# A change to a kernel

A Trainium2 kernel in Tile. Each change is traced through the code before it is run; then its result is given, and at the end why.

## The inputs

From the reference program:

~~~python
kernel_name = 'mk_conv_preact_d4_conv_nchw48_dd09d2'
~~~

The reference program's inputs, by name, type and shape:

~~~text
x: float32 [4, 48, 256, 256]
L0_conv_qkv_w: float32 [144, 48, 1, 1]
L0_conv_dw_w: float32 [144, 1, 3, 3]
L0_conv_proj_w: float32 [48, 48, 1, 1]
L0_conv_temperature: float32 [1, 1, 1]
L1_conv_W1: float32 [48, 16]
L1_conv_b1: float32 [16]
L1_conv_gamma: float32 [8]
L1_conv_beta: float32 [8]
L1_conv_dw_w: float32 [8, 1, 3, 3]
L1_conv_dw_b: float32 [8]
L1_conv_pw_w: float32 [8, 8, 1, 1]
L1_conv_pw_b: float32 [8]
L1_conv_W2: float32 [8, 48]
L1_conv_b2: float32 [48]
L2_conv_down_w: float32 [48, 48, 5]
L2_conv_down_b: float32 [48]
L2_conv_right_w: float32 [48, 48, 5]
L2_conv_right_b: float32 [48]
L2_conv_left_w: float32 [48, 48, 5]
L2_conv_left_b: float32 [48]
L3_conv_down_w: float32 [48, 48, 5]
L3_conv_down_b: float32 [48]
L3_conv_right_w: float32 [48, 48, 5]
L3_conv_right_b: float32 [48]
L3_conv_left_w: float32 [48, 48, 5]
L3_conv_left_b: float32 [48]
~~~

## The kernel

This version passes the check below. Parts that the changes do not touch are left out, as marked.

~~~python
from contextlib import ExitStack
import numpy as np
import concourse.bass as bass
import concourse.tile as tile
from concourse import mybir
from concourse._compat import with_exitstack
F32 = mybir.dt.float32
AF = mybir.ActivationFunctionType
ALU = mybir.AluOpType
AX = mybir.AxisListType
PSUM = bass.MemoryType.PSUM
DRAM = bass.MemoryType.DRAM
B, C, H, W = 4, 48, 256, 256
G = 16
P = 96
# ... lines 16 to 21 stand in the diff
GN_EPS = 1e-5
LN_EPS = 1e-5
def _constants():
    i = np.arange(128)
    p = np.arange(P)
    group = lambda x: (x % C) // 3
    parts = {
        "ident": np.eye(128),
        "mean6": np.pad((group(p)[:, None] == group(p)[None]) / 6.0, ((0, 32), (0, 0))),
        "mean8": (i[:, None] // F == i[None] // F) / float(F),
        "ones": np.ones((128, 128)),
        "half": np.pad((p[:, None] // C == np.arange(2)[None]).astype(float), ((0, 32), (0, 0))),
        "part": np.stack(
            [i < C, (i >= C) & (i < P), i >= P, (i < 16) | (i >= 112), (i >= 16) & (i < 112)], 1
        ).astype(float),
        "sel": np.pad((np.arange(C)[:, None] == np.arange(3 * 128)[None] % C).astype(float), ((0, 80), (0, 0))),
        "avg24": np.concatenate(
            [(group(128 * m + i)[:, None] == group(np.arange(C))[None]) / 24.0 for m in range(3)], 1
        ),
        "of_group": np.pad((p[:, None] == 3 * np.arange(G)[None]).astype(float), ((0, 32), (0, 0))),
    }
    at, n = {}, 0
    for k, v in parts.items():
        at[k] = (n, n + v.shape[1])
        n += v.shape[1]
    return at, np.ascontiguousarray(np.concatenate(list(parts.values()), 1).astype(np.float32))
class Coefs:
    def __init__(self, nc, pool, at, cst):
        self.nc, self.at = nc, at
        self.t = pool.tile([128, cst.shape[1]], F32, tag="cst", name="cst")
        nc.sync.dma_start(self.t, cst)
        self.eps = pool.tile([128, 1], F32, tag="eps", name="eps")
        nc.gpsimd.memset(self.eps, GN_EPS)
    def __getitem__(self, key):
# ... lines 56 to 67 stand in the diff
            pg = psum.tile([P, 1], F32, tag="small", name="pg")
            nc.tensor.matmul(pg, lhsT=self[mean, P], rhs=mv[:, 0:1], start=True, stop=True)
            nc.vector.tensor_copy(m, pg)
            nc.vector.tensor_sub(d, mv[:, 0:1], m)
            nc.vector.tensor_mul(d, d, d)
            nc.vector.tensor_add(d, d, mv[:, 1:2])
        def stds():
            pv = psum.tile([P, 1], F32, tag="small", name="pv")
            nc.tensor.matmul(pv, lhsT=self[mean, P], rhs=d, start=True, stop=True)
            nc.scalar.activation(s, pv, AF.Sqrt, bias=self.eps[:P])
            nc.vector.reciprocal(out[:, 0:1], s)
            nc.vector.scalar_tensor_tensor(out[:, 1:2], m, -1.0, out[:, 0:1], ALU.mult, ALU.mult)
        return [means, stds]
def ahead(items, load, work):
    items = list(items)
    loaded = load(items[0])
    for i, item in enumerate(items):
        now = loaded
        if i + 1 < len(items):
# ... lines 87 to 111 stand in the diff
        for h in range(2):
            p0 = h * HW // 2 + i * n_st
            nc.sync.dma_start(t[h * C : (h + 1) * C], x[b * C : (b + 1) * C, p0 : p0 + n_st])
        def add():
            for c in range(4):
                nc.vector.bn_stats(stat[b][:, i * 4 + c, :], t[:, c * 512 : (c + 1) * 512])
# ... lines 118 to 124 stand in the diff
    nc.sync.dma_start(wqk_sb, wqk)
    wd = wp.tile([P, 3, 3, P], F32, tag="wd", name="wd")
# ... lines 127 to 152 stand in the diff
    wv_sb = wp.tile([C, 2 * 128], F32, tag="wv", name="wv_sb")
    nc.sync.dma_start(wv_sb, wv)
    dwv_sb = wp.tile([C, 9], F32, tag="dwv", name="dwv_sb")
    nc.sync.dma_start(dwv_sb, dwv)
    proj_sb = wp.tile([C, C], F32, tag="proj", name="proj_sb")
# ... lines 158 to 270 stand in the diff
        def keep_tap(tx):
            nc.vector.tensor_copy(pj[:, tx], held["out"])
        def ring_rows():
            out = small([128, 4, P], "prow")
            for s in range(2):
                for q in range(2):
                    for tx in range(3):
                        nc.tensor.matmul(
                            out[:, 2 * s + q, :],
                            lhsT=ends[:, s, 128 * q + tx : 128 * q + tx + 128],
                            rhs=(w0[:, tx, 2], w1[:, tx, 0])[s],
                            start=tx == 0,
                            stop=tx == 2,
                        )
            held["out"] = out
        def ring_cols():
            out = small([128, 4, P], "pcol")
            for s, tx in enumerate((2, 0)):
                at, up = cols[:, s, 1:129], cols[:, s, 0:128]
                for i, todo in enumerate(
                    (((at, wc[:, s, 0]), (up, w1[:, tx, 0])), ((up, wc[:, s, 1]), (at, w0[:, tx, 2])))
                ):
                    for j, (lhsT, rhs) in enumerate(todo):
                        nc.tensor.matmul(out[:, 2 * s + i, :], lhsT=lhsT, rhs=rhs, start=j == 0, stop=j == 1)
            held["out"] = out
        def ring_ends():
            out = small([1, 4, P], "pend")
            for s, tx in enumerate((2, 0)):
                for i, rhs in enumerate((wc[:, s, 1], w1[:, tx, 0])):
                    nc.tensor.matmul(out[:, 2 * s + i, :], lhsT=cols[:, s, 128:129], rhs=rhs, start=True, stop=True)
            held["out"] = out
        ring = []
        def keep_ring(n):
            pos = one.tile([n, 4, P], F32, tag=f"pos{len(ring)}", name="pos")
            neg = one.tile([n, 4, P], F32, tag=f"neg{len(ring)}", name="neg")
            nc.vector.tensor_copy(pos, held["out"])
            nc.vector.tensor_scalar_mul(neg, pos, -1.0)
            ring.append((pos, neg))
        def total():
# ... lines 310 to 316 stand in the diff
            for i, (lhsT, rhs) in enumerate(todo):
                nc.tensor.matmul(out, lhsT=lhsT, rhs=rhs, start=i == 0, stop=i == len(todo) - 1)
            held["out"] = out
        def diagonal():
            g = held["g"] = one.tile([P, P], F32, tag="gs", name="gs")
            nc.vector.tensor_copy(g, held["out"])
            dg = held["dg"] = one.tile([P, P], F32, tag="dg", name="dg")
            nc.vector.tensor_mul(dg, g, k["ident", P][:, :P])
        def norms():
            held["out"] = small([C, P], "pr")
            nc.tensor.matmul(held["out"], lhsT=k["ones", P][:, :C], rhs=held["dg"], start=True, stop=True)
        def soft():
            norm = one.tile([C, P], F32, tag="norm", name="norm")
            nc.vector.tensor_scalar_max(norm, held["out"], 1e-24)
            nc.scalar.activation(norm, norm, AF.Sqrt)
            nc.vector.reciprocal(norm, norm)
            qn = one.tile([C, C], F32, tag="qn", name="qn")
            nc.vector.tensor_mul(qn, norm[:, 0:C], k["ident", C][:, :C])
            rq = one.tile([C, 1], F32, tag="rq", name="rq")
            nc.vector.reduce_sum(rq, qn, axis=AX.X)
            lg = held["lg"] = one.tile([C, C], F32, tag="lg", name="lg")
            nc.vector.tensor_mul(lg, held["g"][:C, C:P], norm[:, C:P])
            nc.vector.tensor_scalar(lg, lg, rq, temp_sb, ALU.mult, ALU.mult)
            mx = one.tile([C, 1], F32, tag="mx", name="mx")
            nc.vector.reduce_max(mx, lg, axis=AX.X)
            nc.vector.tensor_scalar_mul(mx, mx, -1.0)
            nc.scalar.activation(lg, lg, AF.Exp, bias=mx)
            den = one.tile([C, 1], F32, tag="den", name="den")
            nc.vector.reduce_sum(den, lg, axis=AX.X)
            nc.vector.reciprocal(den, den)
            nc.vector.tensor_scalar_mul(lg, lg, den)
        def project():
            held["out"] = small([C, C], "pproj")
            nc.tensor.matmul(held["out"], lhsT=held["lg"], rhs=proj_sb, start=True, stop=True)
        def keep_project():
            pa = held["pa"] = one.tile([C, 9, C], F32, tag="pa", name="pa")
            for t in range(9):
                nc.vector.tensor_scalar_mul(pa[:, t, :], held["out"], dwv_sb[:, t : t + 1])
        def taps(i):
            out = small([128, 3, 3, C], "pw")
# ... lines 357 to 359 left out
        def weights(i):
            py = one.tile([128, 3, 3, C], F32, tag="py", name="py")
            nc.vector.tensor_copy(py, held["out"])
            w = yp.tile([128, 3, 2, C], F32, tag=f"wy{b}_{i}", name=f"wy{b}_{i}")
            part = k["part", 128]
            def put(o, dy, which, more=False):
                at = part[:, which : which + 1]
                if more:
                    nc.vector.scalar_tensor_tensor(w[:, :, o], py[:, dy], at, w[:, :, o], ALU.mult, ALU.add)
                else:
                    nc.vector.tensor_scalar_mul(w[:, :, o], py[:, dy], at)
            if i == 0:
                put(0, 1, 0)
                put(0, 2, 1, True)
                put(0, 0, 2, True)
                put(1, 0, 0)
                put(1, 1, 1, True)
            else:
                put(0, 0, 3)
                put(1, 2, 4)
            wy[b, i] = w
        pieces = []
        for tx in range(3):
            pieces += [lambda tx=tx: by_tap(tx), lambda tx=tx: keep_tap(tx)]
        for make, n in ((ring_rows, 128), (ring_cols, 128), (ring_ends, 1)):
            pieces += [make, lambda n=n: keep_ring(n)]
        pieces += [total, diagonal, norms, soft, project, keep_project]
# ... lines 387 to 398 stand in the diff
        g1.append(yp.tile([128, 2], F32, tag=f"g1_{b}", name="g1"))
        g2.append(yp.tile([128, 2], F32, tag=f"g2_{b}", name="g2"))
        g = coef[b]
        nc.sync.dma_start(g1[b][0:P], g)
        nc.sync.dma_start(g1[b][P:128], g[0:32])
        nc.sync.dma_start(g2[b][0:16], g[32:C])
        nc.sync.dma_start(g2[b][16:112], g)
        nc.sync.dma_start(g2[b][112:128], g[32:C])
    def load(it):
        b, n = it
        t = big.tile([128, 12, W], F32, tag="even", name="t", bufs=2)
        nc.sync.dma_start(t.rearrange("p m w -> p (m w)"), xc[b, n])
        return t[:, :M], t[:, M:]
    def norm(v, t, g, zero):
        nc.gpsimd.memset(v[:, :, 0:1], 0.0)
        nc.gpsimd.memset(v[:, :, W + 1 : W + 2], 0.0)
        nc.scalar.activation(v[:, :, 1 : W + 1], t, AF.Identity, bias=g[:, 1:2], scale=g[:, 0:1])
        for lo, hi, r in zero:
            nc.gpsimd.memset(v[lo:hi, r], 0.0)
    def normed(it, ts):
        b, n = it
        x1n = big.tile([128, M, W + 2], F32, tag="x1n", name="x1n")
        x2n = big.tile([128, 4, W + 2], F32, tag="x2n", name="x2n")
        norm(x1n, ts[0], g1[b], [(P, 128, 0)] if n == 0 else [])
        norm(
            x2n,
            ts[1],
            g2[b],
            [(0, 16, 0)] if n == 0 else [(64, 112, 3)] if n == NB - 1 else [],
        )
        return x1n, x2n
    items = [(b, n) for b in range(B) for n in range(NB)]
    ahead_ = {0: load(items[0])}
    ready = {0: normed(items[0], ahead_[0])}
    stats = {}
    ends = []
    unwritten = []
    def block(u):
        b, n = items[u]
        if n == 0:
            stats[b] = small_p.tile([P, NB * 4, 6], F32, tag="st", name="st")
        held = {}
        def full(c):
            if c == 0:
                if u + 1 < len(items):
                    ahead_[u + 1] = load(items[u + 1])
                while unwritten:
                    unwritten.pop(0)()
                held["ps"] = {}
                held["w"] = [wy[b, i].rearrange("p x r o -> p x (r o)") for i in range(2)]
            ps = (banks if c % 2 else spare).tile([P, 2, W], F32, tag="bank", name="py")
            held["ps"][c] = ps
            x1n = ready[u][0]
            for dx in range(3):
                nc.tensor.matmul(
                    ps, lhsT=held["w"][0][:, dx], rhs=x1n[:, 2 * c : 2 * c + 2, dx : dx + W], start=dx == 0, stop=False
                )
        def rest(q):
            x2n = ready[u][1]
            for dx in range(3):
                for s in range(2):
                    here = slice(64 * s, 64 * s + 64)
                    nc.tensor.matmul(
                        held["ps"][q + 2 * s],
                        lhsT=held["w"][1][here, dx],
                        rhs=x2n[here, 2 * q : 2 * q + 2, dx : dx + W],
# ... lines 465 to 467 left out
            if q == 0:
                held["y"] = big.tile([P, M, W], F32, tag="y", name="y", bufs=2)
# ... lines 470 to 472 left out
            for c in (q, q + 2):
                part = held["y"][:, 2 * c : 2 * c + 2, :]
                nc.vector.tensor_add(part, held["ps"][c], t1[:P, 2 * c : 2 * c + 2, :])
# ... lines 476 to 485 left out
            if n == NB - 1:
                mv = small_p.tile([P, 2], F32, tag="mv", name="mv")
# ... lines 488 to 491 left out
        for piece in block(u):
# ... lines 493 to 498 left out
    todo = [(u, q) for u in range(NB, len(items)) for q in range(2)]
# ... lines 500 to 512 left out
        for piece in tick(t, conv, not todo):
            piece()
def gated_layer(ctx, tc, banks, p_small, x1, x2r, w1, w2, dw, ends, pw, cols, b2, k, coef1, coef2):
    nc = tc.nc
    wp = ctx.enter_context(tc.tile_pool(name="t_w", bufs=1))
    tok = ctx.enter_context(tc.tile_pool(name="t_tok", bufs=1))
    feat = ctx.enter_context(tc.tile_pool(name="t_feat", bufs=2))
    res = ctx.enter_context(tc.tile_pool(name="t_res", bufs=1))
    NJ = H // (2 * R)
    T = W // 4
    CH = 2 * W
    NI = 6
    items = [(b, j) for b in range(B) for j in range(NJ)]
    quarter = [(0, 0), (1, 1), (3, 2), (4, 3), (1, 0), (2, 1), (4, 2), (5, 3)]
    w1_sb = wp.tile([128, 2, 8, 32], F32, tag="w1", name="w1_sb")
# ... lines 528 to 532 left out
    ends_sb = wp.tile([80, 128], F32, tag="ends", name="ends_sb")
# ... lines 534 to 536 left out
    col = wp.tile([128, 6], F32, tag="cols", name="col")
# ... lines 538 to 542 left out
    NN = 4
    n_sb = [wp.tile([128, 2, W + 2], F32, tag=f"n{i}", name=f"n{i}") for i in range(NN)]
    near = [wp.tile([2 * F, 2, W + 2], F32, tag=f"near{i}", name=f"near{i}") for i in range(NN)]
    shifted = [wp.tile([80, 2, W], F32, tag=f"nears{i}", name=f"nears{i}") for i in range(2)]
# ... lines 547 to 556 left out
    for half in range(2):
        ps = p_small.tile([128, 1], F32, tag="small", name="pcsum")
        project(ps, half, lambda t: k["ones", 128][:, 0:1])
        nc.vector.tensor_copy(csum[:, half : half + 1], ps)
    scale, bias = {}, {}
    def strips(b):
        got = []
        for c in range(2):
            spread = feat.tile([P, G], F32, tag="spread", name="spread")
            nc.vector.tensor_scalar_mul(spread, k["of_group", P], coef1[b][:, c : c + 1])
            ps = p_small.tile([128, G], F32, tag="small", name="pstrip")
# ... lines 568 to 571 left out
        scale[b] = got[0]
        bias[b] = feat.tile([128, 2, G], F32, tag="bias", name="bias")
        for half in range(2):
# ... lines 575 to 577 left out
    toks, pairs, xts = {}, {}, {}
    h1s, h2s, ds, sqs, gs, xrs, ys, yrs, stats = {}, {}, {}, {}, {}, {}, {}, {}, {}
    def load(c):
        b, j = items[c]
        t = toks[c] = tok.tile([128, R, 4 * C], F32, tag="tok", name="tok")
        flat = x1[b].rearrange("c n -> (c n)")[j * 2 * R * W * C : (j + 1) * 2 * R * W * C]
        src = flat.rearrange("(k r t n) -> k t r n", k=2, r=R, t=T)
        for kk in range(2):
            nc.sync.dma_start(t[kk * T : (kk + 1) * T], src[kk])
    def relay(c):
        m = pairs[c] = tok.tile([128, 4, R, C], F32, tag="pairs", name="pairs")
# ... lines 589 to 591 left out
    def transposed(c, i):
        m = pairs[c].rearrange("p q r e -> p q (r e)")
        pt = banks.tile([128, 4, 128], F32, tag="bank", name="ptok")
        for q in range(4):
            nc.tensor.transpose(pt[:, q, :], m[:, q, 128 * i : 128 * i + 128], k["ident", 128])
        xt = feat.tile([128, CH], F32, tag="xt", name="xt", bufs=NI)
        xts[c, i] = xt
        if i % 2:
            nc.scalar.copy(xt, pt.rearrange("p q n -> p (q n)"))
        else:
            nc.vector.tensor_copy(xt, pt.rearrange("p q n -> p (q n)"))
    by_token = lambda t: t.rearrange("p (q k t) -> p k q t", q=4, k=2)
    def hidden(c, half):
        b, j = items[c]
        ph = banks.tile([128, CH], F32, tag="bank", name="ph")
        project(ph, half, lambda t: xts[c, t])
        h = feat.tile([128, CH], F32, tag=f"hid{half}", name="h")
        for kk in range(2):
            g = 2 * j + kk
            nc.scalar.activation(
# ... lines 612 to 614 left out
                bias=bias[b][:, half, g : g + 1],
                scale=scale[b][:, g : g + 1],
# ... lines 617 to 623 left out
    def centered(c):
        pm = banks.tile([128, CH], F32, tag="bank", name="pm")
        h2 = h2s.pop(c)
        nc.tensor.matmul(pm, lhsT=k["mean8", 128], rhs=h2, start=True, stop=True)
        d = ds[c] = feat.tile([128, CH], F32, tag="d", name="d")
        nc.vector.tensor_sub(d, h2, pm)
        sq = sqs[c] = feat.tile([128, CH], F32, tag="sq", name="sq", bufs=1)
        nc.gpsimd.tensor_mul(sq, d, d)
    def normed(c):
        b, j = items[c]
        pv = banks.tile([128, CH], F32, tag="bank", name="pvar")
        nc.tensor.matmul(pv, lhsT=k["mean8", 128], rhs=sqs.pop(c), start=True, stop=True)
        v = feat.tile([128, CH], F32, tag="v", name="v", bufs=1)
        nc.scalar.activation(v, pv, AF.Sqrt, bias=eps)
# ... lines 638 to 641 left out
        nc.scalar.activation(
# ... lines 643 to 645 left out
            bias=col[:, 3:4],
            scale=col[:, 2:3],
        )
        here, a, z = near[c % NN], slice(0, F), slice(F, 2 * F)
        top, last = n[0:F], n[128 - F : 128]
# ... lines 651 to 663 left out
    def gate(c):
        n = n_sb[c % NN]
        psp = banks.tile([128, 2, W], F32, tag="bank", name="psp")
# ... lines 667 to 669 left out
        pch = banks.tile([128, 2, W], F32, tag="bank", name="pch")
        nc.tensor.matmul(pch, lhsT=pw_sb, rhs=n[:, :, 1 : W + 1], start=True, stop=True)
        flat = lambda t: t.rearrange("p k w -> p (k w)")
        sp = feat.tile([128, CH], F32, tag="sp", name="sp")
        nc.scalar.activation(sp, flat(psp), AF.Identity, bias=col[:, 4:5])
# ... lines 675 to 677 left out
    def load_x(c, ip):
# ... lines 679 to 682 left out
        src = x1[b].rearrange("c (h w) -> c h w", w=W)[:, 2 * j * R : 2 * (j + 1) * R, :]
        src = src.rearrange("c (q i r) w -> i r c q w", i=2, r=2)
# ... lines 685 to 688 left out
        nc.scalar.activation(t, t, AF.Identity, bias=b2_sb)
    def output(c, ip, alone):
# ... lines 691 to 697 left out
        ps = []
        for q in range(4):
            p = banks.tile([P, 2, W], F32, tag="bank", name="pout")
            here = slice(32 * q, 32 * q + 32)
# ... lines 702 to 724 left out
        def write():
            for r in range(2):
                here = slice(r * C, (r + 1) * C)
# ... lines 728 to 732 left out
    after = []
    unwritten = []
    def finish(c, ip):
        b, j = items[c]
        flat = ys.pop((c, ip)).rearrange("p i a w -> p (i a w)")
        for i in range(4):
            nc.vector.bn_stats(stats[b][:, j * 8 + 4 * ip + i, :], flat[:, i * 512 : (i + 1) * 512])
        if ip and j == NJ - 1:
            mv = feat.tile([P, 2], F32, tag="mv1", name="mv1")
            nc.vector.bn_aggr(mv, stats.pop(b).rearrange("p a b -> p (a b)"))
            after.extend(k.group_norm_pieces(feat, p_small, mv, "mean6", coef2[b]))
    def tick(c, conv, alone):
        n, old = len(items), c - 2
        now, was, new = 0 <= c < n, 0 <= old < n, c + 1 < n
        def first():
# ... lines 748 to 759 left out
        def last():
# ... lines 761 to 806 left out
    got = []
    for pos in range(NPOS):
        lo = pos * C
# ... lines 810 to 815 left out
def scans(ctx, tc, x2r, out, wts, biases, dram, k, coef2, spare):
    nc = tc.nc
    pool = lambda name, bufs, **how: ctx.enter_context(
        tc.tile_pool(name=name, bufs=bufs, reuse_waits="tile", **how)
    )
    RING, SLOT, BIG = 3 * NPOS * 128, 4096, 3 * 4096
    big = [pool("c_big0", 1)]
    wp = pool("c_w", 2)
    work = pool("c_work", 1)
# ... lines 825 to 828 left out
    small = pool("c_ps", 1, space=PSUM)
    psum = pool("c_psum", 1, space=PSUM)
    pieces = pieces_of_lines()
    chunk = lambda m: slice(128 * m, 128 * m + 128)
    NBK = 8
# ... lines 834 to 843 left out
    for layer in range(2):
        b_sb.append(work.tile([128, 3, 3], F32, tag=f"b{layer}", name=f"b{layer}"))
# ... lines 846 to 854 left out
    def step(w, bias, old, new, inp, then=()):
        ps = [spare.tile([128, 512], F32, tag="bank", name="ps")[:, :128] for _ in range(2)]
        ps.append(psum.tile([128, 512], F32, tag="bank", name="ps")[:, :128])
        for n, (m, q) in enumerate(ORDER):
            here, there = slice(0, 128), slice(0, 128)
            if (m, q) == (0, 2):
                here, there = slice(B, 128), slice(0, 128 - B)
            if (m, q) == (2, 0):
                here, there = slice(0, 128 - B), slice(B, 128)
            first = n in (0, 2, 6)
            last = n in (4, 5, 8)
# ... lines 866 to 876 left out
        for piece in then:
            pin(piece())
    def spread(coefs, name):
        ps = small.tile([128, 3, 2 * B], F32, tag="small", name="pspread")
# ... lines 881 to 904 left out
    coefs = spread(coef2[:C].rearrange("p b s -> p (b s)"), "spread0")
    for layer in range(2):
        bias = b_sb[layer]
# ... lines 908 to 911 left out
        Rd = [dram.tile([128, RING], F32, tag=f"R{layer}_{a}", name="R") for a in range(32)]
        flat = lambda t: t.rearrange("p i m n -> p (i m n)")
        KEEP = 5
        def norms(t, x, al):
            got = []
            for m in range(3):
                for b in range(B):
                    def piece(m=m, b=b):
                        g = coefs[:, m, b]
                        dst = t[:, :, m].rearrange("p i (n g b) -> p i n g b", n=NBK, b=B)[:, :, :, :, b]
                        if layer == 0:
                            src = x.rearrange("p (m b i n a g) -> p m b i n a g", m=3, b=B, i=NPOS, n=NBK, a=4)
                            src = src[:, m, b, :, :, al]
                        else:
                            src = x.rearrange("p (m i n b g a) -> p m i n b g a", m=3, i=NPOS, n=NBK, g=4, b=B)
                            src = src[:, m, :, :, b, :, al]
# ... lines 928 to 931 left out
        def copy_rows(x, J):
            def pieces_of(m):
                got = {}
                def one(b):
                    if b == 0:
                        got["t"] = slot_of.take("xr")
                    src = x.rearrange("p (m b i a g) -> p m b i g a", m=3, b=B, a=4, g=4)[:, m, b]
# ... lines 939 to 949 left out
        D = {}
        D[0] = ring_tile("d")
        for piece in norms(D[0][0], xin, 0):
# ... lines 953 to 955 left out
        for a in range(32):
# ... lines 957 to 968 left out
            todo = []
            if a + 1 < 32:
                D[a + 1] = ring_tile("d")
                todo = norms(D[a + 1][0], xin if al < 3 else xnext[0], (al + 1) % 4)
# ... lines 973 to 989 left out
        last = work.tile([128, 3, 128], F32, tag="last", name="last")
# ... lines 991 to 1055 left out
        ready = {}
        R = {}
# ... lines 1058 to 1062 left out
        R[0] = ring_tile("r")
# ... lines 1064 to 1127 left out
        for t_ in reversed(range(32)):
            n, gl = t_ // 4, t_ % 4
            t, h = R.pop(t_)
            for j in reversed(range(NPOS)):
# ... lines 1132 to 1134 left out
                then = [stats.pop(0)] if stats else []
# ... lines 1136 to 1144 left out
                if layer == 1 and wl < NPOS and (wl % 2 == 0 or wc < 2):
                    to = 1 if wc < 2 else 2
                    for m in range(3):
                        here = slice(512 * wl, 512 * (wl + to))
                        nc.sync.dma_start(out[n, chunk(m), here], s[m][:, here])
# ... lines 1150 to 1152 left out
                if layer == 0 and wl % 16 == 0:
                    half = wl // 16
                    for m in range(3):
                        for b in range(B):
                            def stat(m=m, b=b, s=s, at=2 * n + half, half=half):
                                v = s[m].rearrange("p (q b e) -> p q b e", b=B, e=16)[:, :, b]
                                return nc.vector.bn_stats(parts[:, m, b, at, :], v[:, :, 8 * half : 8 * half + 8])
                            stats.append(stat)
                    if half == 0:
                        if n > 0:
                            write_Y(s, n, 0, 512)
                            written.append(n)
                        done.append(hs)
            give(h)
            look_ahead()
            while ring_of.free and min(R, default=t_) > 0:
                new = min(R, default=t_) - 1
                R[new] = ring_tile("r")
                nc.sync.dma_start(flat(R[new][0]), Rd[new])
        for f in stats:
            f()
        if layer == 0:
# ... lines 1175 to 1180 left out
            mv = work.tile([128, 3, B, 2], F32, tag="mv", name="mv")
            for m in range(3):
                for b in range(B):
                    nc.vector.bn_aggr(mv[:, m, b], parts[:, m, b].rearrange("p a b -> p (a b)"))
            mean = work.tile([C, 2 * B], F32, tag="mean", name="mean")
            av = k["avg24", 128].rearrange("p (m c) -> p m c", m=3)
            def average(src, dst, cols):
                ps = small.tile([C, B], F32, tag="small", name="pavg")
                for m in range(3):
                    nc.tensor.matmul(ps, lhsT=av[:, m], rhs=src[:, m], start=m == 0, stop=m == 2)
                return ps
            gc = work.tile([C, B, 2], F32, tag="gc", name="gc")
            nc.vector.tensor_copy(mean[:, :B], average(mv[:, :, :, 0], None, B))
            ps = small.tile([128, 3, B], F32, tag="small", name="pmean")
            for m in range(3):
                nc.tensor.matmul(ps[:, m], lhsT=k["sel", C][:, chunk(m)], rhs=mean[:, :B], start=True, stop=True)
            dev = work.tile([128, 3, B], F32, tag="dev", name="dev")
            nc.vector.tensor_sub(dev, mv[:, :, :, 0], ps)
            nc.vector.tensor_mul(dev, dev, dev)
            nc.vector.tensor_add(dev, dev, mv[:, :, :, 1])
            nc.scalar.activation(mean[:, B:], average(dev, None, B), AF.Sqrt, bias=k.eps[:C])
            nc.vector.reciprocal(gc[:, :, 0], mean[:, B:])
            nc.vector.scalar_tensor_tensor(gc[:, :, 1], mean[:, :B], -1.0, gc[:, :, 0], ALU.mult, ALU.mult)
            coefs = spread(gc.rearrange("p b s -> p (b s)"), "spread1")
@with_exitstack
def program(ctx, tc, a, out, at):
    nc = tc.nc
    const = ctx.enter_context(tc.tile_pool(name="const", bufs=1))
    dram = ctx.enter_context(tc.tile_pool(name="dram", bufs=1, space=DRAM))
    k = Coefs(nc, const, at, a["cst"])
    coefs = [
        [const.tile([P, 2], F32, tag=f"coef{layer}_{b}", name=f"coef{layer}_{b}") for b in range(B)]
        for layer in range(2)
    ]
    coef2 = const.tile([P, B, 2], F32, tag="coef2", name="coef2")
    spare = ctx.enter_context(tc.tile_pool(name="spare", bufs=2, space=PSUM))
    x1 = [dram.tile([C, HW], F32, tag=f"x1_{b}", name=f"x1_{b}") for b in range(B)]
    x2r = [dram.tile([8 * C, 8, 1024], F32, tag=f"x2r_{b}", name=f"x2r_{b}") for b in range(B)]
    def gated(ctx, tc, banks, p_small):
        names = ("w1", "w2", "dw", "ends", "pw", "cols", "b2")
# ... lines 1221 to 1227 stand in the diff
    for i in range(n):
        out[i, :, i, :] = m
    return out.reshape(n * m.shape[0], n * m.shape[1])
def _layout(v):
    v = {name: np.asarray(x) for name, x in v.items()}
    a = {"x": v["x"].reshape(B * C, HW)}
    xp = np.pad(v["x"], ((0, 0), (0, 0), (1, 1), (0, 0)))
    xc = np.zeros((B, NB, 128, 12, W), v["x"].dtype)
    for n in range(NB):
        every = lambda c, h, m: xp[:, c, h + 1 : h + 2 * m : 2]
        h0, t = n * R, xc[:, n]
        t[:, 0:C, 0:8] = every(slice(0, C), h0, 8)
        t[:, C:P, 0:8] = every(slice(0, C), h0 + 1, 8)
        t[:, P:128, 0:8] = every(slice(0, 32), h0 - 1, 8)
        for s, (before, past) in enumerate((((0, 16), (16, 64)), ((112, 128), (64, 112)))):
# ... lines 1243 to 1248 stand in the diff
    a["dwqk"] = dw[: 2 * C].reshape(2 * C, 3, 3).transpose(2, 1, 0).reshape(9, 2 * C)
    c = np.arange(C)
    a["wv"] = qkv[2 * C :][:, np.concatenate([c, c, c[:32], c[32:], c, c, c[32:]])]
    a["dwv"] = dw[2 * C :]
    a["projT"] = v["L0_conv_proj_w"].reshape(C, C).T
    a["temp"] = v["L0_conv_temperature"].reshape(1)
    W1, W2 = v["L1_conv_W1"], v["L1_conv_W2"]
    w1 = np.zeros((6 * 128, 2, 4, 4, F), W1.dtype)
    for r in range(R):
        w1[r * C : (r + 1) * C, :, r // 4, r % 4, :] = W1.reshape(C, 2, F)
    w1 = w1.reshape(6, 128, 2, 4, 32)
    quarter = [(0, 0), (1, 1), (3, 2), (4, 3), (1, 0), (2, 1), (4, 2), (5, 3)]
    a["w1"] = np.stack([w1[t, :, :, q, :] for t, q in quarter], 2)
    w2 = np.zeros((4, 2, 2, F, 2, 2, C), W2.dtype)
    tap = v["L1_conv_dw_w"].reshape(F, 3, 3)
    dw1 = np.zeros((R, F, 3, R, F), tap.dtype)
    near = np.zeros((80, R, F), tap.dtype)
    f = np.arange(F)
# ... lines 1267 to 1269 left out
    for r in range(R):
        for dy in range(3):
            if 0 <= r + dy - 1 < R:
                for dx in range(3):
                    dw1[r + dy - 1, f, dx, r, f] = tap[:, dy, dx]
    for dx in range(3):
        near[32 * dx + f, 0, f] = tap[:, 0, dx]
        near[32 * dx + F + f, R - 1, f] = tap[:, 2, dx]
    a["w2"] = w2.reshape(128, 2, P)
    a["dw"] = dw1.reshape(128, 3, 128)
    a["ends"] = near.reshape(80, 128)
    a["pw"] = _block_diag(v["L1_conv_pw_w"].reshape(F, F).T, G)
    one = np.stack(
# ... lines 1283 to 1292 left out
    a["cols"] = np.concatenate([one] * R, 0)
    a["b2"] = np.concatenate([v["L1_conv_b2"]] * 2).reshape(P, 1)
    f = np.arange(3 * 128)
    line = np.repeat(np.arange(3) * NPOS, 3 * 128) - NPOS + np.tile(f // C, 3)
    for layer in (2, 3):
        ws, bs = [], []
        for way in ("down", "right", "left"):
# ... lines 1300 to 1302 left out
            full = np.where(near, w[(f % C)[None], np.tile(f % C, 3)[:, None], np.clip(t, 0, 4)], 0)
            full = full.reshape(3, 3, 128, 3, 128)
            group = {(0, 2): 0, (2, 0): 2}
            ws.append(np.stack([full[group.get((m, q), 1), q, :, m] for m, q in ORDER], 1).reshape(128, 9 * 128))
            bs.append(np.tile(v[f"L{layer}_conv_{way}_b"], NPOS).reshape(3, 128).T)
        a[f"c{layer}w"] = np.stack(ws, 0).astype(np.float32)
        a[f"c{layer}b"] = np.stack(bs, 1).reshape(128, 9)
    return {name: np.ascontiguousarray(x) for name, x in a.items()}
def _in_order(out):
    out = out.reshape(8, NPOS, C, NPOS, 8, B, 4, 4)
    return np.ascontiguousarray(out.transpose(5, 2, 4, 7, 1, 0, 6, 3)).reshape(B, C, H, W)
def kernel(**inputs):
# ... lines 1315 to 1317 left out
    at, arrays["cst"] = _constants()
# ... lines 1319 to 1328 left out
~~~

## The check

Each version is built for the chip and then run in the instruction-level simulator with its race detector on. The run must end, and the outputs must be finite and agree with the reference within bounds. A version can fail by a data race, a semaphore race, a deadlock, NaN or inf, wrong values, a read of memory that it has not written, or a refusal by the build. The simulator fills memory that was never written with NaN and refuses most reads of bytes that still belong to an earlier tile. Tile gives a tile its slot at its first write; tiles of one tag take their slots in the order in which the code first writes them, while other ready work may be reordered; a deadlock over slots is found when the kernel is built.

## Change 1, to the kernel above

~~~diff
--- before.py
+++ after.py
@@ -16,6 +16,9 @@
 HW = H * W
 R = 16
 NB = H // R
+PH, PW = 16, 32
+HALO = PW + 4
+NPT = 4
 F = 8
 NPOS = 8
 ORDER = [(0, 0), (0, 1), (1, 1), (1, 0), (0, 2), (1, 2), (2, 1), (2, 0), (2, 2)]
@@ -56,12 +59,13 @@
         name, n = key
         lo, hi = self.at[name]
         return self.t[:n, lo:hi]
-    def group_norm(self, work, psum, mv, mean, out):
-        for piece in self.group_norm_pieces(work, psum, mv, mean, out):
+    def group_norm(self, work, psum, mv, mean, out, m):
+        for piece in self.group_norm_pieces(work, psum, mv, mean, out, m):
             piece()
-    def group_norm_pieces(self, work, psum, mv, mean, out, name=""):
+    def group_norm_pieces(self, work, psum, mv, mean, out, m=None, name=""):
         nc = self.nc
-        m = work.tile([P, 1], F32, tag=f"gn_m{name}", name="gn_m")
+        if m is None:
+            m = work.tile([P, 1], F32, tag=f"gn_m{name}", name="gn_m")
         d = work.tile([P, 1], F32, tag=f"gn_d{name}", name="gn_d")
         s = work.tile([P, 1], F32, tag=f"gn_s{name}", name="gn_s")
         def means():
@@ -87,25 +91,23 @@
             loaded = load(items[i + 1])
         work(item, now)
 @with_exitstack
-def layers01(ctx, tc, x, xc, x1, wqk, dwqk, wv, dwv, projT, temp, k, coef, coef1, gated, spare):
+def layers01(ctx, tc, x, xp, xe, inside, xc, x1, wqk, dwqk, wv, dwv, projT, temp, k, coef, coef1, gated, spare):
     nc = tc.nc
     yp = ctx.enter_context(tc.tile_pool(name="a_y", bufs=1))
-    big = ctx.enter_context(tc.tile_pool(name="a_big", bufs=1))
     small_p = ctx.enter_context(tc.tile_pool(name="a_small", bufs=2))
     p_small = ctx.enter_context(tc.tile_pool(name="a_ps", bufs=1, space=PSUM))
     sctx = ExitStack()
     wp = sctx.enter_context(tc.tile_pool(name="a_w", bufs=1))
     sums_p = sctx.enter_context(tc.tile_pool(name="a_sums", bufs=2))
-    tp = sctx.enter_context(tc.tile_pool(name="a_t", bufs=3))
     work = sctx.enter_context(tc.tile_pool(name="a_work", bufs=2))
     one = sctx.enter_context(tc.tile_pool(name="a_one", bufs=1))
     pctx = ExitStack()
-    p_t = pctx.enter_context(tc.tile_pool(name="a_pt", bufs=2, space=PSUM))
+    patch = pctx.enter_context(tc.tile_pool(name="a_patch", bufs=2, side="right"))
     p_acc = pctx.enter_context(tc.tile_pool(name="a_pg", bufs=1, space=PSUM))
     M = R // 2
     half = k["half", P]
-    rows_of = lambda b: x[b * C : (b + 1) * C, :].rearrange("c (h w) -> c h w", w=W)
     n_st = M * W
+    mean = [work.tile([P, 1], F32, tag="mean0", name=f"mean0_{b}", bufs=B) for b in range(B)]
     stat = [work.tile([P, NB * 4, 6], F32, tag="st0", name=f"st0_{b}", bufs=B) for b in range(B)]
     def input_stats(b, i):
         t = sums_p.tile([P, n_st], F32, tag="sx", name="sx")
@@ -118,7 +120,7 @@
             if i == NB - 1:
                 mv = work.tile([P, 2], F32, tag="mv0", name="mv0")
                 nc.vector.bn_aggr(mv, stat[b].rearrange("p a b -> p (a b)"))
-                k.group_norm(work, p_small, mv, "mean6", coef[b])
+                k.group_norm(work, p_small, mv, "mean6", coef[b], mean[b])
         return add
     ahead(range(NB), lambda i: input_stats(0, i), lambda i, add: add())
     wqk_sb = wp.tile([P, P], F32, tag="wqk", name="wqk_sb")
@@ -127,26 +129,18 @@
     nc.gpsimd.dma_start(wd.rearrange("p x y o -> p (x y o)"), dwqk.rearrange("t o -> (t o)").partition_broadcast(P))
     for t in range(9):
         nc.vector.tensor_mul(wd[:, t // 3, t % 3, :], wd[:, t // 3, t % 3, :], wqk_sb)
-    wu = wp.tile([P, 4, 3, P], F32, tag="wu", name="wu")
-    we = wp.tile([P, 3, 3, P], F32, tag="we", name="we")
-    wo = wp.tile([P, 3, 3, P], F32, tag="wo", name="wo")
-    halves = wp.tile([P, 2], F32, tag="halves", name="halves")
-    nc.vector.tensor_scalar_mul(halves, half, 0.5)
+    inside_sb = wp.tile([C, 6 * 128], F32, tag="inside", name="inside_sb")
+    nc.sync.dma_start(inside_sb, inside)
+    wd2 = wp.tile([112, 9 * P], F32, tag="wd2", name="wd2")
+    nc.gpsimd.memset(wd2, 0.0)
+    for lo, at in ((0, 0), (C, 64)):
+        nc.sync.dma_start(wd2[at : at + C], wd[lo : lo + C].rearrange("p x y o -> p (x y o)"))
     w0 = wp.tile([P, 3, 3, P], F32, tag="w0", name="w0")
     w1 = wp.tile([P, 3, 3, P], F32, tag="w1", name="w1")
     wc = wp.tile([P, 2, 2, P], F32, tag="wc", name="wc")
     for i in range(3):
         nc.vector.tensor_scalar_mul(w0[:, i], wd[:, i], half[:, 0:1])
         nc.vector.tensor_scalar_mul(w1[:, i], wd[:, i], half[:, 1:2])
-        nc.vector.tensor_scalar_mul(we[:, i], wd[:, i], halves[:, 0:1])
-    nc.vector.tensor_copy(wu[:, 0], w1[:, 0])
-    nc.vector.tensor_copy(wu[:, 3], w0[:, 2])
-    for i in range(2):
-        nc.vector.tensor_add(wu[:, 1 + i], w0[:, i], w1[:, i + 1])
-    for i in range(3):
-        nc.vector.tensor_scalar_mul(wo[:, i], wd[:, i], halves[:, 1:2])
-        if i:
-            nc.vector.tensor_add(wo[:, i], wo[:, i], w0[:, i - 1])
     for side, tx in enumerate((2, 0)):
         nc.vector.tensor_add(wc[:, side, 0], w0[:, tx, 1], w1[:, tx, 2])
         nc.vector.tensor_add(wc[:, side, 1], w0[:, tx, 0], w1[:, tx, 1])
@@ -158,113 +152,121 @@
     nc.sync.dma_start(proj_sb, projT)
     temp_sb = wp.tile([C, 1], F32, tag="temp", name="temp_sb")
     nc.gpsimd.dma_start(temp_sb, temp.partition_broadcast(C))
-    shifted = [wp.tile([128, R + 2, P], F32, tag=f"xs{i}", name=f"xs{i}") for i in range(3)]
-    for t in shifted:
-        nc.gpsimd.memset(t, 0.0)
     late = []
     def some_late():
         if late:
             late.pop(0)()
     def edges_of(b):
+        raw = work.tile([P, 2, H // 2 + W], F32, tag="edge", name="edge", bufs=1)
+        nc.scalar.dma_start(raw.rearrange("p s n -> p (s n)"), xe[b])
+        flat = raw.rearrange("p s n -> p (s n)")
         cols = work.tile([P, 2, H // 2 + 2], F32, tag="cols", name="cols")
         ends = work.tile([P, 2, W + 2], F32, tag="ends", name="ends")
-        nc.gpsimd.memset(cols, 0.0)
-        nc.gpsimd.memset(ends, 0.0)
+        g = coef[b]
+        for t, lo, n in ((cols, 0, H // 2), (ends, H, W)):
+            nc.gpsimd.memset(t, 0.0)
+            src = flat[:, lo : lo + 2 * n].rearrange("p (s n) -> p s n", s=2)
+            nc.scalar.activation(t[:, :, 1 : n + 1], src, AF.Identity, bias=g[:, 1:2], scale=g[:, 0:1])
         return cols, ends
-    def products(b):
-        acc = [p_acc.tile([P, n], F32, tag=f"acc{i}", name=f"acc{i}") for i, n in enumerate((3 * P, 3 * P, 2 * P))]
-        cols, ends = edges_of(b)
-        before = []
-        def load(n):
-            raw = big.tile([128, 12, W], F32, tag="even", name="raw", bufs=2)[:P, :M]
-            for r in range(2):
-                nc.sync.dma_start(raw[r * C : (r + 1) * C], rows_of(b)[:, n * R + r : n * R + r + R - 1 : 2, :])
-            return raw
-        def transposed(n, raw):
-            g = coef[b]
-            xn = sums_p.tile([P, M, W], F32, tag="xn", name="xn")
-            nc.scalar.activation(xn, raw, AF.Identity, bias=g[:, 1:2], scale=g[:, 0:1])
-            for s in range(2):
-                nc.gpsimd.tensor_copy(cols[:, s, 1 + n * M : 1 + (n + 1) * M], xn[:, :, s * (W - 1)])
-            for s, (nn, m) in enumerate(((0, 0), (NB - 1, M - 1))):
-                if n == nn:
-                    nc.gpsimd.tensor_copy(ends[:, s, 1 : W + 1], xn[:, m, :])
-            xt = tp.tile([128, R + 2, P], F32, tag="xt", name="xt")
-            if before:
-                nc.gpsimd.tensor_copy(xt[:, 0:2, :], before[-1][:, R : R + 2, :])
-            else:
-                nc.gpsimd.memset(xt[:, 0:2, :], 0.0)
-            for q in range(M // 2):
-                pt = p_t.tile([128, 4, 2, C], F32, tag="pt", name="pt")
-                for m in range(2):
-                    for s in range(2):
-                        nc.tensor.transpose(
-                            pt[:, 2 * m : 2 * m + 2, s, :], xn[:, 2 * q + m, s : s + W - 1 : 2], k["ident", P][:, :P]
-                        )
-                nc.vector.tensor_copy(
-                    xt[:, 2 + 4 * q : 6 + 4 * q, :].rearrange("p r o -> p (r o)"), pt.rearrange("p r s c -> p (r s c)")
-                )
-            before.append(xt)
-            xs = shifted[n % 3]
-            flat = lambda t, lo, hi: t[lo:hi].rearrange("p r o -> p (r o)")
-            nc.sync.dma_start(flat(xs, 0, 112), flat(xt, 1, 113))
-            nc.sync.dma_start(flat(xs, 112, 127), flat(xt, 113, 128))
-            return xt, xs
-        def sums(n, ts):
-            xt, xs = ts
-            for h in range(R):
-                first, last = n == 0 and h == 0, n == NB - 1 and h == R - 1
-                here, past = slice(h, h + 3), slice(h, h + 2)
-                nc.tensor.matmul(acc[0], lhsT=xt[:, h + 2, :], rhs=xt[:, here, :], start=first, stop=last)
-                nc.tensor.matmul(acc[1], lhsT=xt[:, h + 2, :], rhs=xs[:, here, :], start=first, stop=last)
-                nc.tensor.matmul(acc[2], lhsT=xs[:, h + 2, :], rhs=xt[:, past, :], start=first, stop=last)
-                some_late()
-        loaded, ready, adding = load(0), None, []
-        for n in range(NB + 1):
-            if n < NB:
-                now, loaded = loaded, load(n + 1) if n + 1 < NB else None
-                new = transposed(n, now)
-            if n < NB and b + 1 < B:
-                adding.append(input_stats(b + 1, n))
-            if n > 0:
-                sums(n - 1, ready)
-                if adding:
-                    adding.pop(0)()
-            ready = new
-        sb = []
-        for i, t in enumerate(acc):
-            c = one.tile([P, t.shape[1] // P, 2, C], F32, tag=f"accs{i}", name=f"accs{i}")
-            v = c.rearrange("p r s c -> p (r s c)")
-            if i == 1:
-                nc.scalar.copy(v, t)
-            else:
-                nc.vector.tensor_copy(v, t)
-            sb.append(c)
-        return sb, cols, ends
+    def means_of(b):
+        dm = work.tile([C, C], F32, tag="dm", name="dm")
+        nc.vector.tensor_scalar(dm, k["ident", C][:, :C], mean[b][:C], -1.0, ALU.mult, ALU.mult)
+        ps = p_small.tile([128, 6, C], F32, tag="small", name="pmask")
+        for i in range(6):
+            nc.tensor.matmul(ps[:, i], lhsT=inside_sb[:, 128 * i : 128 * i + 128], rhs=dm, start=True, stop=True)
+        t = work.tile([128, 6, C], F32, tag="means", name="means")
+        nc.vector.tensor_copy(t, ps)
+        return t
+    def weights_of(b):
+        g = work.tile([112, 1], F32, tag="g2", name="g2")
+        for lo, at in ((0, 0), (C, 64)):
+            nc.scalar.dma_start(g[at : at + C], coef[b][lo : lo + C, 0:1])
+        t = one.tile([112, 3, 3, P], F32, tag="wdg", name="wdg", bufs=2)
+        for at in (0, 64):
+            here = slice(at, at + C)
+            nc.gpsimd.tensor_scalar_mul(t[here].rearrange("p x y o -> p (x y o)"), wd2[here], g[here])
+        return t
+    N2 = PH // 2
+    rows_of = lambda t, n: t.rearrange("p (r e) -> p r e", r=n)
+    def load_rows(b, q):
+        t = patch.tile([128, 4, HALO * C], F32, tag="raw", name="raw")
+        lo = 0 if q == 0 else 2
+        nc.sync.dma_start(t[:, lo:], rows_of(xp[b], PH + 2)[:, 2 * q + lo : 2 * q + 4])
+        return t
+    def centered(b, q, raw, last, means):
+        lo = 0 if q == 0 else 2
+        v = 3 if q == N2 - 1 else 0
+        if q:
+            nc.scalar.copy(raw[:, 0:2], last[:, 2:4])
+        wide = raw[:, lo:].rearrange("p r (w c) -> p r w c", c=C)
+        for i, w0, w1 in ((0, 2, PW + 2), (1, 0, 2), (2, PW + 2, HALO)):
+            here = wide[:, :, w0:w1]
+            mean = means[:, v + i : v + i + 1].unsqueeze(1).to_broadcast([128, 4 - lo, w1 - w0, C])
+            nc.vector.tensor_add(here, here, mean)
+    def points(raw, half):
+        lo = half * PW // 2
+        d = [raw[:, i, lo * C : (lo + PW // 2 + 4) * C] for i in range(4)]
+        r = [raw[:, i, (lo + 2) * C : (lo + 2 + PW // 2) * C] for i in range(2)]
+        bt = patch.tile([128, NPT, (PW // 2 + 4) * C], F32, tag="moving", name="moving")
+        at = patch.tile([128, 2, PW // 2 * C], F32, tag="still", name="still")
+        nc.vector.tensor_sub(bt[:, 0], d[0], d[2])
+        nc.vector.tensor_add(bt[:, 1], d[1], d[2])
+        nc.vector.tensor_add(at[:, 0], r[0], r[1])
+        nc.vector.tensor_sub(bt[:, 2], d[2], d[1])
+        nc.vector.tensor_sub(at[:, 1], r[0], r[1])
+        nc.vector.tensor_sub(bt[:, 3], d[1], d[3])
+        return [r[0], at[:, 0], at[:, 1], r[1]], bt
+    def sums(acc, u, ab):
+        still, moving = ab
+        for j in range(0, PW // 2, 2):
+            for i in range(NPT):
+                for s in range(2):
+                    w = j + s
+                    nc.tensor.matmul(
+                        acc[i][64 * s : 64 * s + C],
+                        lhsT=still[i][:, w * C : (w + 1) * C],
+                        rhs=moving[:, i, w * C : (w + 5) * C],
+                        start=u == 0 and j == 0,
+                        stop=u == NU - 1 and j == PW // 2 - 2,
+                    )
+            some_late()
+    def lags_of(acc):
+        kept = []
+        for i in range(NPT):
+            t = one.tile([112, 5 * C], F32, tag=f"acc_sb{i}", name=f"acc_sb{i}")
+            for at in (0, 64):
+                here = slice(at, at + C)
+                by = (1.0, 0.5, 0.5, 1.0)[i]
+                if i % 2:
+                    nc.scalar.mul(t[here], acc[i][here], by)
+                else:
+                    nc.vector.tensor_scalar_mul(t[here], acc[i][here], by)
+            kept.append(t)
+        lags = [one.tile([112, 5, C], F32, tag=f"lag{d}", name=f"lag{d}") for d in range(3)]
+        for at in (0, 64):
+            here = slice(at, at + C)
+            m = [t[here] for t in kept]
+            out = [t[here].rearrange("p x c -> p (x c)") for t in lags]
+            nc.gpsimd.tensor_sub(out[1], m[1], m[2])
+            nc.gpsimd.tensor_add(m[1], m[1], m[2])
+            nc.gpsimd.tensor_add(out[0], m[0], m[1])
+            nc.gpsimd.tensor_sub(out[2], m[1], m[3])
+            nc.gpsimd.tensor_scalar_mul(lags[0][here, 2], lags[0][here, 2], 0.5)
+        return lags
     wy = {}
-    def attention(b, sb, cols, ends):
-        s1, s2, s3 = sb
+    def attention(b, lags, wdg, cols, ends):
         small = lambda shape, name: p_small.tile(shape, F32, tag="small", name=name)
         pj = one.tile([C, 3, 3, P], F32, tag="pj", name="pj")
         held = {}
-        def by_tap(tx):
-            X = tx - 1
+        def by_tap(to):
             out = small([C, 3, P], "ptap")
             todo = []
             for d in range(3):
-                r, n = 2 - d, 3 - d
-                if d == 0:
-                    todo += [(s1[:, r, 0], we[:, tx], n), (s1[:, r, 1], wo[:, tx], n)]
-                else:
-                    todo += [(s1[:, r, 0], wu[:, X + 2, d:], n), (s1[:, r, 1], wu[:, X + 1, d:], n)]
-                if X >= 0:
-                    todo.append((s2[:, r, 0], wu[:, X, d:], n))
-                if X == 1:
-                    todo.append((s2[:, r, 1], wu[:, 0, d:], n))
-                if d and X == -1:
-                    todo.append((s3[:, r, 0], wu[:, 3, d:], n))
-                if d and X <= 0:
-                    todo.append((s3[:, r, 1], wu[:, X + 3, d:], n))
+                for tx in range(3):
+                    if d or to >= tx:
+                        for lo in (0, 64):
+                            here = slice(lo, lo + C)
+                            todo.append((lags[d][here, to - tx + 2, :], wdg[here, tx, d:, :], 3 - d))
             for i, (lhsT, rhs, n) in enumerate(todo):
                 nc.tensor.matmul(out[:, :n, :], lhsT=lhsT, rhs=rhs, start=i == 0, stop=i == len(todo) - 1)
             held["out"] = out
@@ -310,7 +312,7 @@
             out = small([P, P], "pgram")
             todo = []
             for t in range(9):
-                a, w = pj[:, t // 3, t % 3, :], wd[:C, t // 3, t % 3, :]
+                a, w = pj[:, t // 3, t % 3, :], wdg[:C, t // 3, t % 3, :]
                 todo += [(a, w), (w, a)]
             for pos, neg in ring:
                 todo += [(neg[:, i, :], pos[:, i, :]) for i in range(4)]
@@ -387,12 +389,43 @@
         for i in range(2):
             pieces += [lambda i=i: taps(i), lambda i=i: weights(i)]
         return pieces
-    for b in range(B):
-        got = products(b)
-        while late:
-            some_late()
-        late.extend(attention(b, *got))
+    NU = 2 * N2
+    fed = NU - 2
+    adding, raws, of_batch = [], {(0, 0): load_rows(0, 0)}, {}
+    todo, acc, ready = None, None, None
+    for g in range(B * NU + 1):
+        b, u = divmod(g, NU)
+        if g < B * NU:
+            q, part = divmod(u, 2)
+            if u == 0:
+                of_batch[b] = (means_of(b), weights_of(b), *edges_of(b))
+            if part == 0:
+                now = (b, q)
+                then = (b, q + 1) if q + 1 < N2 else (b + 1, 0)
+                if then[0] < B:
+                    raws[then] = load_rows(*then)
+                centered(b, q, raws[now], raws.get((b, q - 1)), of_batch[b][0])
+                raws.pop((b, q - 1), None)
+            new = points(raws[b, q], part)
+            if b + 1 < B and u < fed:
+                for n in range(u * NB // fed, (u + 1) * NB // fed):
+                    while len(adding) > 1:
+                        adding.pop(0)()
+                    adding.append(input_stats(b + 1, n))
+        if g > 0:
+            b, u = divmod(g - 1, NU)
+            if u == 0:
+                acc = [p_acc.tile([128, 512], F32, tag=f"acc{i}", name=f"acc{i}")[:, : 5 * C] for i in range(NPT)]
+            sums(acc, u, ready)
+            while adding and (len(adding) > 1 or u >= fed - 1):
+                adding.pop(0)()
+            if u == NU - 1:
+                while late:
+                    some_late()
+                late.extend(attention(b, lags_of(acc), *of_batch.pop(b)[1:]))
+        ready = new
     pctx.close()
+    big = ctx.enter_context(tc.tile_pool(name="a_big", bufs=1, side="right", reuse_waits="tile"))
     banks = ctx.enter_context(tc.tile_pool(name="a_banks", bufs=5, space=PSUM))
     g1, g2 = [], []
     for b in range(B):
@@ -1221,7 +1254,7 @@
         to = [coef2[:, b] for b in range(B)]
         return gated_layer(ctx, tc, banks, p_small, x1, x2r, *(a[n] for n in names), k, coefs[1], to)
     names = ("wqk", "dwqk", "wv", "dwv", "projT", "temp")
-    layers01(tc, a["x"], a["xc"], x1, *(a[n] for n in names), k, coefs[0], coefs[1], gated, spare)
+    layers01(tc, a["x"], a["xp"], a["xe"], a["inside"], a["xc"], x1, *(a[n] for n in names), k, coefs[0], coefs[1], gated, spare)
     scans(tc, x2r, out, (a["c2w"], a["c3w"]), (a["c2b"], a["c3b"]), dram, k, coef2, spare)
 def _block_diag(m, n):
     out = np.zeros((n, m.shape[0], n, m.shape[1]), m.dtype)
@@ -1243,6 +1276,17 @@
             t[:, before[0] : before[1], 8:] = every(slice(32, C), h0 + 8 * s - 1, 4)
             t[:, past[0] : past[1], 8:] = every(slice(0, C), h0 + 8 * s + 2, 4)
     a["xc"] = xc.reshape(B, NB, 128, 12 * W)
+    wide = np.pad(v["x"], ((0, 0), (0, 0), (2, 0), (2, 2)))[:, :, ::-1]
+    h = (H // PH - 1 - np.arange(H // PH))[:, None] * PH + np.arange(PH + 2)
+    w = np.arange(W // PW)[:, None] * PW + np.arange(HALO)
+    a["xp"] = wide[:, :, h[:, None, :, None], w[None, :, None, :]].transpose(0, 2, 3, 4, 5, 1).reshape(B, 128, -1)
+    pairs = v["x"].reshape(B, C, H // 2, 2, W)
+    side = pairs[..., [0, W - 1]].transpose(0, 3, 1, 4, 2).reshape(B, P, -1)
+    end = pairs[:, :, [0, -1]].transpose(0, 3, 1, 2, 4).reshape(B, P, -1)
+    a["xe"] = np.concatenate([side, end], 2)
+    i = np.arange(128)
+    kinds = [v & s for v in (i >= 0, i >= W // PW) for s in (i >= 0, i % 8 > 0, i % 8 < 7)]
+    a["inside"] = np.tile(np.concatenate(kinds).astype(v["x"].dtype), (C, 1))
     qkv = v["L0_conv_qkv_w"].reshape(3 * C, C)
     dw = v["L0_conv_dw_w"].reshape(3 * C, 9)
     a["wqk"] = np.tile(qkv[: 2 * C].T, (2, 1))
~~~

### Trace

1. Hunks in order.
- Constants PH=16, PW=32, HALO=36, NPT=4.
- `group_norm` takes the mean tile `m` from the caller; the default keeps the old call in `finish` valid.
- `layers01`: new inputs; `a_big` leaves this place; `a_t` and `a_pt` go; SBUF pool `a_patch` (bufs=2, right side) enters; tag `mean0` with bufs=B.
- `input_stats` passes `mean[b]`.
- `wu/we/wo` go; `inside_sb` [48,768] and `wd2` [112,864] (memset, then two DMAs) come.
- `products` is replaced by `edges_of`, `means_of`, `weights_of` (tags `g2`, `wdg`), `load_rows` (`raw`), `centered`, `points` (`moving`, `still`), `sums` (PSUM `acc0..3`), `lags_of`; `by_tap` is rewritten.
- `total` reads `wdg[:C]`.
- New main loop over g; `a_big` reopened after `pctx.close()`.
- `program` and `_layout`: `xp`, `xe`, `inside`.

2. PSUM space. `spare` 2, `a_ps` 1, `acc0..3` 4 gives 7 of 8 banks. After `pctx.close()`: 2+1+5 = 8. `pmask` is 288 floats, inside one bank.

3. SBUF per partition while `a_patch` is open. `raw` 2×27648, `moving` 2×15360, `still` 2×6144 give 98304 B. Printed tags of `a_w` are about 23.5 KB, `a_sums` 16384, `a_work` about 21.5 KB, `a_one` about 36 KB with `wdg`, `acc_sb`, `lag`, `a_y` 9216, `const` about 4.7 KB, `a_small` 3 KB. The sum is near 212 KB against roughly 213 KB, so it needs bytes.
- `a_w`: 384+3456+3072+3456+3456+3456+1536+1024+36+192+4 = 20072.
- `a_work`: 16+6144+16+24+3072+2080+4128+384+2304+8 = 18176.
- `a_one`: 6912+3840+2880+3456+9216+384×3+192×2+16+1728+1728 = 31312.
- `const`: (128+96+128+128+2+5+384+144+16)×4 = 4124, plus about 100.
- Total: 98304+20072+16384+18176+31312+9216+4224+3088 = 200776 B, before padding. That corrects the rough sum: about 12 KB remain below about 208 KiB.

4. Slots of `raw`, two in number. At g=0: (0,0) held, (0,1) loaded. At g=2: `load_rows(0,2)` needs the slot of (0,0). Its readers are `nc.scalar.copy(raw[:, 0:2], last[:, 2:4])` into (0,1), and `sums` u=0,1 through `r[0]`, `r[1]`. The load is written earlier in the code than the copy and than `sums(acc, 1, ready)`, but it writes a different tile. Could this be a cycle? The copy needs only (0,0) centred and the slot of (0,1), already given. `sums` u=1 needs `points` of g=1. Neither depends on (0,2), and other ready work may be reordered, so the DMA simply starts later. At g=14, `then=(1,0)` waits for (0,6), whose readers are the copy at g=14 and `sums` u=12,13; same shape of dependence. At b=3,q=7 `then[0] < B` skips the load.

5. `moving`/`still`: the tile of g is written while that of g−1 awaits `sums`; two slots suffice. `sx`: `while len(adding) > 1` leaves at most one pending before the append, two live, bufs=2.

6. Are the statistics of b+1 finished before use? fed=14; u=0 gives n in range(0,1), u=6 gives range(6,8), u=13 range(14,16): all 16. At g=14 the second part has u=13 ≥ fed−1, so `adding` drains and `coef[1]`, `mean[1]` are written before `means_of(1)` at g=16.

7. Coverage of `raw`. For q=0 the DMA writes rows 0:4; for q>0 rows 2:4, and the copy fills 0:2. Source rows end at 2·7+4 = 18 = PH+2. `centered` covers columns 2:34, 0:2, 34:36. In `points`, half=1 reads columns 16..36; `sums` w=15 reads `moving` up to 20·C and `still` up to 16·C. All in bounds.

8. Do unwritten partitions 48..63 get read? `g2`, `wdg`, `acc_sb`, `lag` and `acc` are read only through `here` = 0:48 or 64:112, or `[:C]`, and each of those ranges is written. `wd2` is memset whole. Paired SBUF inputs start at the same partition. GpSimd touches no PSUM; `nc.scalar.mul` and the vector op evacuate.

9. Accumulation bits. The Trainium skill, "PSUM — Partial Sum Buffer", states that a first matmul clears the bits of its bank only on the 32-partition quadrants it writes, and warns that two groups in one quadrant collide. `acc[i][0:48]` occupies quadrants 0–1 and `acc[i][64:112]` quadrants 2–3, each with its own `start` at u=0, j=0. The groups are independent; both are K=128, so no row tiles are involved.

10. `by_tap` alternates `for lo in (0, 64)`: `lhsT=lags[d][here, ...]`, `rhs=wdg[here, tx, d:, :]`, both 48 partitions, into the same `out[:, :n, :]`. The Trainium skill, "TensorE: Matmul & The Clock Gate", takes the row position from the operands' start partition and says matmuls in different row groups run concurrently. So lo=0 is row tile 0 and lo=64 row tile 64. Do both write one bank × quadrant? `out = small([C, 3, P], "ptap")` is one tile, 288 floats, partitions 0..47. For to=0: matmul 0 (d=0, tx=0, lo=0, start) and matmul 1 (lo=64) are adjacent on TensorE and write the same bytes. The Trainium skill, "PSUM — Partial Sum Buffer", says different row tiles may not access one bank at the same time, that software must synchronise them, and that such writes raise the collision. Tile gives two TensorE instructions queue order only. Each `some_late()` pops the whole piece, so nothing lies between them. By contrast `rest` in the passing code sends s=0,1 to `held["ps"][q + 2 * s]`, separate tiles, and the old `by_tap` used 96 partitions from 0 throughout. No printed line orders these writes.

11. When is it met? `attention(0, ...)` is queued at g=16 and its first piece, `by_tap(0)`, runs inside `sums` at g=17. Steps 2–9 found nothing earlier.

12. Remaining places. `small` single slot: 16 pieces plus 4 are popped 8 per `sums`, from g=17; `pr`-type tiles are read by the next piece, and `pmask` is traced at u=0 when `late` is empty, after draining. Pieces for b=3 are drained in lines left out. `wdg`, `cols`, `ends` have two slots: batch b+1 is written at g=16(b+1) while b is pending, and b−1 finished long before. `lag` index `to - tx + 2` stays in 0..4. Masks: `dm` summed over 48 rows gives −mean×mask; flipped rows 16,17 are padding for i<8, matching v=3 at q=7. The centred sums with `wdg` scale equal the normalised input, so values look consistent.

13. Weighing. Space, slots and coverage close. The one open fault is step 10, structural and present on every schedule. A build refusal over the new broadcast operand or this same pattern is possible but less supported. The forecast is a PSUM bank conflict in `by_tap`.

Verdict before the run: it fails with a data race (chance of passing: 35 in 100).

### Result

The version failed with a data race.

~~~text
PsumBankConflict: PSUM bank conflict (core 0): PE WRITE(ptap_1737) and the earlier PE WRITE(ptap_1737) both use PSUM bank 2, partitions 0-31, and nothing orders them: the earlier instruction is PE instruction #1054 and engine PE is only synchronized with PE instructions through #1040. PSUM collision: two Tensor Engine matmuls from different row tiles (stationary operands at SBUF partitions 0 and 64, tiling mode 64x64) write the same PSUM bank quadrant (partitions 0-47 and 0-47) without ordering. The PE array runs different row tiles of one tiling mode concurrently; on trn2 this is NRT error 1004 (PSUM_COLLISION) at 4 or more fp32 columns per matmul and silently wrong sums at 1-2 columns.
Prior Instruction I-1738 :  PE Matmult wait:S[Pool_49]>=16 out=[dt.float32@ptap_1737_set:[[288, 48], [1, 288]]] in=[dt.float32@wdg_302_set:[[864, 48], [1, 288]], dt.float32@lag0_1700_set+96:[[240, 48], [1, 48]]] start_tensor_calc=True stop_tensor_calc=False tile_size=(64, 64) tile_position=(0, 0) 
Current Instruction I-1739 :  PE Matmult wait:S[Pool_49]>=20 out=[dt.float32@ptap_1737_set:[[288, 48], [1, 288]]] in=[dt.float32@wdg_302_set+55296:[[864, 48], [1, 288]], dt.float32@lag0_1700_set+15456:[[240, 48], [1, 48]]] start_tensor_calc=False stop_tensor_calc=False tile_size=(64, 64) tile_position=(64, 0) 
~~~

## Trying a fix

Step 10 found this fault. I-1738 and I-1739 are its first two `by_tap` matmuls, `lag0`/`wdg` at partitions 0 and 64, both into `ptap_1737`, bank 2. PE is synchronized only through #1040, before #1054. One 112-partition contraction needs zeros at 48..63 of both operands.

~~~diff
--- before.py
+++ after.py
@@ -180,10 +180,9 @@
     def weights_of(b):
         g = work.tile([112, 1], F32, tag="g2", name="g2")
+        nc.vector.memset(g, 0.0)
         for lo, at in ((0, 0), (C, 64)):
             nc.scalar.dma_start(g[at : at + C], coef[b][lo : lo + C, 0:1])
         t = one.tile([112, 3, 3, P], F32, tag="wdg", name="wdg", bufs=2)
-        for at in (0, 64):
-            here = slice(at, at + C)
-            nc.gpsimd.tensor_scalar_mul(t[here].rearrange("p x y o -> p (x y o)"), wd2[here], g[here])
+        nc.gpsimd.tensor_scalar_mul(t.rearrange("p x y o -> p (x y o)"), wd2, g)
         return t
     N2 = PH // 2
@@ -244,4 +243,6 @@
             kept.append(t)
         lags = [one.tile([112, 5, C], F32, tag=f"lag{d}", name=f"lag{d}") for d in range(3)]
+        for t in lags:
+            nc.vector.memset(t[32:64], 0.0)
         for at in (0, 64):
             here = slice(at, at + C)
@@ -265,7 +266,5 @@
                 for tx in range(3):
                     if d or to >= tx:
-                        for lo in (0, 64):
-                            here = slice(lo, lo + C)
-                            todo.append((lags[d][here, to - tx + 2, :], wdg[here, tx, d:, :], 3 - d))
+                        todo.append((lags[d][:, to - tx + 2, :], wdg[:, tx, d:, :], 3 - d))
             for i, (lhsT, rhs, n) in enumerate(todo):
                 nc.tensor.matmul(out[:, :n, :], lhsT=lhsT, rhs=rhs, start=i == 0, stop=i == len(todo) - 1)
~~~

Every `by_tap` matmul now starts at partition 0 and spans 112 partitions, so one row tile writes `ptap`. Rows 48..63 contribute zero times zero: `wd2` is already zeroed, `g2` and the gap of each `lag` become so. The Vector memset precedes the Pool writes on partitions 32..47 through a tracked dependence. No tile or bank is added. What remains is a fault behind this one, in values or in the reopened `a_big`; passing is more likely than not. Chance of passing: 77 in 100.

The patched version passed the check.

The pass confirms that the pair was the fault and that the zeroed gap leaves the sums within bounds; the patched version was not run on a chip. The try asked for zeros at 48..63 of both operands, which is more than the sum needs: zeros in one operand and written finite values in the other also contribute nothing. The patch cures the fault, adding no ordering between matmuls. It gives up the split of each `by_tap` contraction into two row tiles and adds small memsets per batch, keeping the rest of the change. The hunks were not tested singly, and no other printed place needs the same repair.

## Why change 1 failed

The rule is in the message and in the PSUM page of the Trainium skill that step 10 cites: different row tiles of one tiling mode may run at once and must not write one bank quadrant unsynchronised. The two agree. Before the change `by_tap` used 96-partition operands from partition 0, a single row tile, so queue order sufficed.

A chip would be harmed: at 288 columns both sources give error 1004 (not run on a chip).

The trace in hindsight. Step 10 decided it, naming the first two matmuls of `by_tap(0)`, the pair reported.

Step 11 holds: `attention(0, ...)` is queued at g=16 and `by_tap(0)` runs inside `sums` at g=17.

Step 4's list of the readers of (0,0) is incomplete: `centered` and `points` read that tile too, `points` at g=0 and g=1. The list for (0,6) has the same gap. None of these reads depends on the tile whose load waits, so its conclusion stands.

Step 12 is false in "16 pieces plus 4": 6+6+6+4 = 22 pieces, popped 8, 8, 6 at g=17, 18, 19.

Step 3's terms add up to 200776, but two small ones are too large: in `a_work` the tags `gn_d` and `gn_s` take 16 B, not 24, since `group_norm` now receives `mean[b]` and allocates no `gn_m` there, and in `a_one` the tags `rq`, `mx` and `den` take 12 B, not 16. Its 9216 B for `a_y` also leaves out the printed tags `g1_*` and `g2_*`, 64 B in all. The step counted printed tags only, before padding; the build accepting the kernel settles space. It also settles step 13's doubt about refusal of the broadcast operand. Step 12's drain for b=3 rested on left-out lines; the pass of the patched version settles that and the value argument in the simulator only.

To carry over. When a change splits a contraction into matmuls of one tiling mode whose operands start at different SBUF partitions (here 0 and 64, K=48), check whether they write the same PSUM bank quadrant; queue order on TensorE does not separate row tiles of one tiling mode. Merging them into one matmul that spans a gap requires the gap partitions of both operands to be written, with zeros in at least one and finite values in the other.
